# A change to a kernel

A Trainium2 kernel in raw Bass. Each change is traced through the code before it is run; then its result is given, and at the end why.

## The inputs

From the reference program:

~~~python
kernel_name = 'mk_adj_resnorm_d1_adj_r2_10e70f'
_drawn_inputs = setup_inputs
def setup_inputs(seed: int=0):
    np.random.seed(seed)
    _w = jnp.asarray
    def _rec_inputs():
        import jax
        import jax.numpy as jnp
        _gk = jax.random.key(seed)
        x = 7.22e-05 + 1 * jax.random.normal(jax.random.fold_in(_gk, 1), (64, 128, 256), jnp.float32)
        _a = jax.random.bernoulli(jax.random.fold_in(_gk, 2), 0.125, (128, 128))
        _a = jnp.logical_or(_a, jnp.swapaxes(_a, -1, -2))
        _a = jnp.logical_or(_a, jnp.eye(128, dtype=bool))
        _af = _a.astype(jnp.float32)
        _af = _af * jax.random.uniform(jax.random.fold_in(_gk, 3), (128, 128), jnp.float32, 0.05, 0.00390622)
        adj = _af
        return (x, adj)
    x, adj = _rec_inputs()
    def _L0_gnn_setup():
        import jax, jax.numpy as jnp
        import numpy as np
        B, N, D, T = (64, 128, 256, 3)
        def _lin(v, W, b):
            return jnp.einsum('...i,oi->...o', v, W) + b
        key = jax.random.key(seed)
        ks = jax.random.split(key, 12)
        s2 = 1.0 / np.sqrt(2 * D)
        s1 = 1.0 / np.sqrt(D)
        return {'x': jax.random.normal(ks[0], (B, N, D), jnp.float32), 'in_mat': jax.random.uniform(ks[1], (N, N), jnp.float32) / N, 'out_mat': jax.random.uniform(ks[2], (N, N), jnp.float32) / N, 'w3_w': jax.random.normal(ks[3], (D, 2 * D), jnp.float32) * s2, 'w3_b': jnp.zeros((D,), jnp.float32), 'u3_w': jax.random.normal(ks[4], (D, D), jnp.float32) * s1, 'u3_b': jnp.zeros((D,), jnp.float32), 'w4_w': jax.random.normal(ks[5], (D, 2 * D), jnp.float32) * s2, 'w4_b': jnp.zeros((D,), jnp.float32), 'w5_w': jax.random.normal(ks[6], (D, 2 * D), jnp.float32) * s2, 'w5_b': jnp.zeros((D,), jnp.float32), 'u5_w': jax.random.normal(ks[7], (D, D), jnp.float32) * s1, 'u5_b': jnp.zeros((D,), jnp.float32)}
    _L0_gnn_all = _L0_gnn_setup()
    _L0_gnn_in = {k: v for k, v in _L0_gnn_all.items() if k in ('w3_w', 'w3_b', 'u3_w', 'u3_b', 'w4_w', 'w4_b', 'w5_w', 'w5_b', 'u5_w', 'u5_b')}
    del _L0_gnn_all
    return {'x': x, 'adj': adj, 'L0_gnn_w3_w': _L0_gnn_in['w3_w'], 'L0_gnn_w3_b': _L0_gnn_in['w3_b'], 'L0_gnn_u3_w': _L0_gnn_in['u3_w'], 'L0_gnn_u3_b': _L0_gnn_in['u3_b'], 'L0_gnn_w4_w': _L0_gnn_in['w4_w'], 'L0_gnn_w4_b': _L0_gnn_in['w4_b'], 'L0_gnn_w5_w': _L0_gnn_in['w5_w'], 'L0_gnn_w5_b': _L0_gnn_in['w5_b'], 'L0_gnn_u5_w': _L0_gnn_in['u5_w'], 'L0_gnn_u5_b': _L0_gnn_in['u5_b']}
def setup_inputs(seed=0):
    import zlib
    import numpy as np
    out = dict(_drawn_inputs(seed))
    spreads = {'L0_gnn_w3_b': (0.0, 0.442),
     'L0_gnn_u3_b': (0.0, 0.387),
     'L0_gnn_w4_b': (0.0, 0.8),
     'L0_gnn_w5_b': (0.0, 0.1),
     'L0_gnn_u5_b': (0.0, 0.1)}
    factors = {'L0_gnn_w4_w': 3.296}
    for name, (base, spread) in spreads.items():
        noise = np.random.default_rng([zlib.crc32(name.encode()), seed]).standard_normal(out[name].shape)
        drawn = base * np.exp(spread * noise) if base else spread * noise
        out[name] = jnp.asarray(drawn.astype(out[name].dtype))
    for name, factor in factors.items():
        out[name] = (out[name] * factor).astype(out[name].dtype)
    return out
~~~

## The kernel

This version passes the check below. Parts that the changes do not touch are left out, as marked.

~~~python
import math
from contextlib import ExitStack
import concourse.bass as bass
from concourse import mybir
F32 = mybir.dt.float32
F32R = mybir.dt.float32r
ALU = mybir.AluOpType
ACT = mybir.ActivationFunctionType
STEPS = 3
SLOTS = 4
P = 128
EPS = 1e-5
def build(nc, x_rows, first_rows, second_rows, lead, x_cols, w3_t, w4_t, w5_t, u5_t, biases, out_rows):
    N, B, D = out_rows.shape
    ROWS = 512
    GB = ROWS // N
    C = D // P
    HB = GB // 2
    HALF = ROWS // 2
    FR = STEPS * SLOTS
    ROUNDS = B // (GB * SLOTS)
    BLK = 32
    QUADS = P // BLK
    LINE = C * GB * BLK
    WIDE = QUADS * LINE
    DMA = 16
    assert N == P and C == 2 and GB == 4 and ROUNDS * GB * SLOTS == B
    turned_h = [nc.dram_tensor(f"turned_h{k}", [P, QUADS, LINE], F32).ap() for k in range(2)]
    turned_a = nc.dram_tensor("turned_a", [P, QUADS, LINE], F32).ap()
    ctx = ExitStack()
    with ctx:
        def sb(name, shape, dt=F32):
            return ctx.enter_context(nc.sbuf_tensor(name, shape, dt))
        def ps(name):
            return ctx.enter_context(nc.psum_tensor(name, [P, 2, ROWS], F32))
        def sem(name):
            return ctx.enter_context(nc.semaphore(name))
        ident = sb("ident", [P, P])
# ... lines 39 to 52 left out
        BZ, BR, BV = range(3)
        xT = [lead_in[:, C * D:].rearrange("p (c r) -> p c r", c=C)]
        xT += [sb(f"xT{q}", [P, C, ROWS]) for q in range(1, SLOTS)]
        hT = [sb(f"hT{q}", [P, C, ROWS]) for q in range(SLOTS)]
        hn = [sb(f"hn{q}", [P, QUADS, C, GB, BLK]) for q in range(SLOTS)]
        stats = [sb(f"stats{q}", [P, GB, 6]) for q in range(SLOTS)]
        meanvar = [sb(f"meanvar{q}", [P, GB, 2]) for q in range(SLOTS)]
        var_eps = [sb(f"var_eps{q}", [P, GB]) for q in range(SLOTS)]
        neg_mean = [sb(f"neg_mean{q}", [P, GB]) for q in range(SLOTS)]
        rstd = [sb(f"rstd{q}", [P, GB]) for q in range(SLOTS)]
# ... lines 63 to 83 left out
        dz = sb("dz", [P, C, ROWS])
        ps_v, ps_a = ps("ps_v"), ps("ps_a")
        ps_g = [ps(f"ps_g{k}") for k in range(2)]
        def f32(t):
            return t.bitcast(F32)
        def half(t, h):
            return t[:, :, h * HALF:(h + 1) * HALF]
        def by_chunk(bank):
            return bank.rearrange("p (c r) -> p c r", c=C)
        def flat(t):
            return t.rearrange("p f c b i -> p (f c b i)")
        def by_block(t):
            return t[:, :, :].rearrange("p q (x i) -> p q x i", i=BLK)
        def quads_first(t):
            return t[:, :, :].rearrange("p c (b q s) -> p q (c b) s", q=QUADS, s=BLK)
        def by_batch(bank):
            return bank.rearrange("p (b d) -> p b d", b=HB)
# ... lines 101 to 112 left out
        xh_ready = [sem(f"xh_ready{q}") for q in range(SLOTS)]
# ... lines 114 to 118 left out
        rstd_ready = [sem(f"rstd_ready{q}") for q in range(SLOTS)]
        shift_ready = [sem(f"shift_ready{q}") for q in range(SLOTS)]
        normed = [sem(f"normed{q}") for q in range(SLOTS)]
# ... lines 122 to 145 left out
        tail_zpre, tail_z, tail_zd, tail_h = sem("tail_zpre"), sem("tail_z"), sem("tail_zd"), sem("tail_h")
# ... lines 147 to 152 left out
        def frames(i, j):
            return FR * i + (j + 1)
        def moves(i, j):
            return QUADS * DMA * (STEPS * i + j // SLOTS + 1)
        def parks(i, j):
            return DMA * (FR // 2 * i + j // 2 + 1)
        def turn(i, q):
            return SLOTS // 2 * i + (q // 2 + 1)
        def split_aggregates(i, j):
            return FR * i + (j - 1)
        def rows_loads(i, q):
            return DMA * (turn(i, q) - 1)
        def after(i, j, n):
            return (i, j + n) if j + n < FR else (i + 1, j + n - FR)
        def xT_loads(i, q):
            return DMA * (i if q == 0 else i + 1)
        def frame_before(i, j):
            return (i, j - 1) if j > 0 else (i - 1, FR - 1)
        def two_before(i, j):
            return (i, j - 2) if j >= 2 else (i - 1, j - 2 + FR)
        def h_of(j):
            return xT[j] if j < SLOTS else hT[j % SLOTS]
        PREPARED = (W4, W5, W3, U5)
        SUMMED = {W4: 1, W5: 2, W3: 4}
        def weight(k):
            return square[k - U3] if k in (U3, U5) else wsum[k]
        def y_bank(q, b):
            if q == SLOTS - 2:
                return by_batch(ps_a[:, b // HB, :])[:, b % HB, :]
            if b < HB:
                return ps_g[0][:, b, 0:D]
            return ps_v[:, b - HB, 0:D]
        block = ctx.enter_context(nc.Block())
        @block.sync
        def _(sp):
            def load_cols(i, q):
                sp.dma_start(xT[q][:, :, :], x_cols[bass.ds(SLOTS * i + q, 1), :, :, :]
                             .rearrange("g p c r -> p (g c) r")).then_inc(xT_loaded[q], DMA)
            def load_rows(i, q):
                sp.dma_start(flat(x_in[q % 2][:, :, :, :, :]),
                             x_rows[bass.ds(SLOTS * i + q, 1), :, :].rearrange("g p x -> p (g x)"))\
                  .then_inc(x_loaded[q % 2], DMA)
            def reload_rows(i, q):
                oi, oq = (i, q - 2) if q >= 2 else (i - 1, q + 2)
                sp.wait_ge(hn_lo_ready, split_aggregates(oi, oq))
                load_rows(i, q)
            def park_h(i, j):
                sp.wait_ge(hb_ready, frames(i, j))
                sp.dma_start(turned_h[j % 2], hb[j % 2][:, :, :]).then_inc(hb_parked[j % 2], DMA)
            def move_h(i, j):
                sp.wait_ge(hb_parked[j % 2], parks(i, j))
                for n in range(QUADS):
                    sp.dma_start(hn[j % SLOTS][n * BLK:(n + 1) * BLK, :, :, :, :].rearrange("r f c b i -> r f (c b i)"),
                                 turned_h[j % 2][:, n, :].rearrange("(f r) x -> r f x", f=QUADS))\
                      .then_inc(moved[j % SLOTS], DMA)
            def park_a(i, j):
                sp.wait_ge(ab_ready, split_aggregates(i, j))
                sp.dma_start(turned_a, ab[:, :, :]).then_inc(ab_parked, DMA)
            def move_a(i, j, first=False):
                sp.wait_ge(ab_parked, DMA * split_aggregates(i, j))
                if not first:
                    sp.wait_ge(a_lo_ready, 2 * frames(*frame_before(i, j)))
                for f in range(QUADS):
                    sp.dma_start(aT[f * BLK:(f + 1) * BLK, :, :],
                                 turned_a[:, f, :].rearrange("(n r) x -> r n x", n=QUADS)).then_inc(a_moved, DMA)
            def store(i, q):
                sp.wait_ge(normed[q], GB * (i + 1))
                sp.dma_start(out_rows[:, bass.ds((SLOTS * i + q) * GB, GB), :],
                             y[q % 2][:, :, :]).then_inc(stored[q % 2], DMA)
            def frame(i, j, carry, refill, second=True):
                if refill and j == FR - 1:
                    reload_rows(i + 1, 2)
                elif carry and j == 0:
                    reload_rows(i, 3)
                bi, bj = frame_before(i, j)
# ... lines 228 to 231 left out
                if second:
                    park_a(*after(i, j, 2))
                    move_a(*after(i, j, 2))
                if (carry or j > 0) and refill and bj >= FR - SLOTS:
                    load_cols(bi + 1, bj % SLOTS)
                if refill and j in (4, 5):
                    reload_rows(i + 1, j - 4)
            for k in range(2):
                sp.sem_inc(stored[k], DMA)
            wide_in = [w3_t, w4_t, w5_t]
            def load_wide(k):
                sp.dma_start(wide[k][:, :, :, :], wide_in[k]).then_inc(w_loaded[k], DMA)
            sp.wait_ge(neg_half_ready, 1)
            sp.dma_start(xT[0][:, 1, :], x_cols[0, :, 1, :]).then_inc(xT_first[1], DMA)
            load_wide(W4)
            sp.dma_start(bias_in[:, :, :], biases).then_inc(bias_loaded, DMA)
# ... lines 248 to 258 left out
            EARLY = SLOTS
            for j in range(1, EARLY):
                frame(0, j, False, False)
            with sp.Fori(1, ROUNDS) as i:
                for j in range(EARLY, FR):
                    frame(i - 1, j, True, True)
                for j in range(EARLY):
                    frame(i, j, True, True)
            last = ROUNDS - 1
            for j in range(EARLY, FR - 1):
                frame(last, j, True, False, second=j + 2 < FR)
            for q in (0, 1, 2):
                store(last, q)
            for hf in range(2):
                for b in range(hf * HB, (hf + 1) * HB):
                    sp.wait_ge(tail_normed[b], 1)
                sp.dma_start(out_rows[:, B - GB + hf * HB:B - GB + (hf + 1) * HB, :],
                             y_tail[:, hf * HB:(hf + 1) * HB, :]).then_inc(tail_stored, DMA)
            sp.wait_ge(stored[0], DMA * (SLOTS // 2 * ROUNDS + 1))
            sp.wait_ge(stored[1], DMA * (SLOTS // 2 * ROUNDS))
            sp.wait_ge(tail_stored, DMA * 2)
        @block.tensor
        def _(pe):
            def product(dst, lhs_hi, lhs_lo, rhs_hi, rhs_lo, first, last):
                nc.tensor.matmul(dst, lhs_lo, rhs_hi, start=first, stop=False, skip_group_check=True)
                nc.tensor.matmul(dst, lhs_hi, rhs_lo, start=False, stop=False, skip_group_check=True)
                return nc.tensor.matmul(dst, lhs_hi, rhs_hi, start=False, stop=last, skip_group_check=True)
            def dense(dst, k, oc, hi, lo, start, stop):
                for kc in range(C):
                    cols = slice(oc * P, (oc + 1) * P)
                    done = product(dst[:, oc, :], wt_hi[k][:, kc, cols], wt_lo[k][:, kc, cols],
                                   hi[:, kc, :], lo[:, kc, :], start and kc == 0, stop and kc == C - 1)
                return done
            def first_aggregate(j):
                pe.wait_ge(rows_second if j == 1 else rows_first, DMA)
                for hf in range(2):
                    bank = by_chunk(ps_a[:, hf, :])
                    for bb in range(HB):
                        b = hf * HB + bb
                        for c in range(C):
                            done = nc.tensor.matmul(bank[:, c, bb * N:(bb + 1) * N],
                                                    x_first[j][:, b, c * P:(c + 1) * P],
                                                    adjT[:, :], start=True, stop=True)
                    done.then_inc(a_ready, 1)
            def aggregate(i, j, first=False):
                pe.wait_ge(hn_hi_ready, split_aggregates(i, j))
                pe.wait_ge(hn_lo_ready, split_aggregates(i, j))
                if first:
                    pe.wait_ge(adj_lo_ready, 1)
                    pe.wait_ge(a_lo_ready, 2 * frames(0, 1))
                else:
                    pe.wait_ge(ab_ready, split_aggregates(*frame_before(i, j)))
                for k in range(2):
                    cols = slice(k * ROWS, (k + 1) * ROWS)
                    product(ps_a[:, k, :], adjT_hi[:, :], adjT_lo[:, :], hn_hi[:, cols], hn_lo[:, cols],
                            True, True).then_inc(a_ready, 1)
            def u_product(i, j):
                pe.wait_ge(hT_hi_ready, C * frames(i, j))
                pe.wait_ge(hT_lo_ready, C * frames(i, j))
                for oc in range(C):
                    dense(ps_g[j % 2], U3, oc, hT_hi, hT_lo, True, False)
            def update_product(i, j, carry):
                if carry or j >= 2:
                    pe.wait_ge(z_ready, C * frames(*two_before(i, j)))
                u_product(i, j)
            def gate_r(i, j):
                pe.wait_ge(a_hi_ready, 2 * frames(i, j))
                pe.wait_ge(a_lo_ready, 2 * frames(i, j))
                for oc in range(C):
                    dense(ps_g[j % 2], W4, oc, aT_hi, aT_lo, False, True).then_inc(rpre_ready, 1)
            def gate_z(i, j):
                for oc in range(C):
                    pe.wait_ge(r_ready, C * frames(i, j) - 1 + oc)
                    dense(ps_g[j % 2], W3, oc, aT_hi, aT_lo, False, True).then_inc(zpre_ready, 1)
            def value(i, j, carry):
                for oc in range(C):
                    if carry or j > 0:
                        pe.wait_ge(d_ready, C * frames(*frame_before(i, j)) - 1 + oc)
                    dense(ps_v, W5, oc, aT_hi, aT_lo, True, False)
            def second_half(i, j, carry):
                gate_r(i, j)
                value(i, j, carry)
                if j < FR - 1:
                    gate_z(i, j)
            def candidate(i, j):
                pe.wait_ge(rh_hi_ready, C * frames(i, j))
                pe.wait_ge(rh_lo_ready, C * frames(i, j))
                for oc in range(C):
                    dense(ps_v, U5, oc, rh_hi, rh_lo, False, True).then_inc(vpre_ready, 1)
            def weight_ready(k):
                pe.wait_ge(wt_hi_ready, PREPARED.index(k) + 1)
                pe.wait_ge(wt_lo_ready, PREPARED.index(k) + 1)
            def part(dst, w, k, oc, kc, state, start, stop):
                return nc.tensor.matmul(dst[:, oc, :], w[k][:, kc, oc * P:(oc + 1) * P], state[:, kc, :],
                                        start=start, stop=stop, skip_group_check=True)
            def first_u():
                pe.wait_ge(u3_hi_ready, 1)
# ... lines 356 to 362 left out
                for kc in range(C):
                    pe.wait_ge(hT_lo_ready, kc + 1)
                    for oc in range(C):
                        part(ps_g[0], wt_hi, U3, oc, kc, hT_lo, False, False)
            def first_dense(dst, k, start, stop, done):
                pe.wait_ge(wt_hi_ready, PREPARED.index(k) + 1)
                pe.wait_ge(a_hi_ready, 2)
                for kc in range(C):
                    for oc in range(C):
                        part(dst, wt_hi, k, oc, kc, aT_hi, start and kc == 0, False)
                pe.wait_ge(a_lo_ready, 2)
                for kc in range(C):
# ... lines 375 to 377 left out
                for oc in range(C):
                    for kc in range(C):
                        end = part(dst, wt_lo, k, oc, kc, aT_hi, False, stop and kc == C - 1)
                    if done:
                        end.then_inc(done, 1)
            def keep_warm(n):
                for _ in range(n):
                    nc.tensor.transpose(ps_g[0][:, 0, 0:P], ident[:, :], ident[:, :])
            def first_round():
                pe.wait_ge(ident_ready, 1)
# ... lines 388 to 395 left out
                update_product(0, 1, False)
                weight_ready(U5)
                candidate(0, 0)
                aggregate(0, 2, first=True)
                for j in range(1, FR - 2):
                    frame(0, j, False)
                second_half(0, FR - 2, False)
            def frame(i, j, carry):
                second_half(i, j, carry)
                update_product(*after(i, j, 1), carry)
                aggregate(*after(i, j, 2))
                candidate(i, j)
            first_round()
            with nc.Fori(1, ROUNDS, engines=(pe.engine,), hint_back_edge=True) as i:
                update_product(i - 1, FR - 1, True)
                aggregate(i, 0)
                candidate(i - 1, FR - 2)
                second_half(i - 1, FR - 1, True)
                gate_z(i - 1, FR - 1)
                update_product(i, 0, True)
                aggregate(i, 1)
                candidate(i - 1, FR - 1)
                for j in range(FR - 2):
                    frame(i, j, True)
                second_half(i, FR - 2, True)
            last = ROUNDS - 1
            candidate(last, FR - 2)
            update_product(last, FR - 1, True)
            gate_r(last, FR - 1)
            def output(q, c, dst):
                for b in range(GB):
                    done = nc.tensor.transpose(by_batch(dst[:, b // HB, :])[:, b % HB, c * P:(c + 1) * P],
                                               hT[q][:, c, b * N:(b + 1) * N], ident[:, :])
                    if c == C - 1 and b % HB == HB - 1:
                        done.then_inc(y_transposed, 1)
            def last_gate_z(oc, hf):
                rows = slice(hf * HALF, (hf + 1) * HALF)
                for kc in range(C):
                    cols = slice(oc * P, (oc + 1) * P)
                    done = product(ps_g[1][:, oc, rows], wt_hi[W3][:, kc, cols], wt_lo[W3][:, kc, cols],
                                   aT_hi[:, kc, rows], aT_lo[:, kc, rows], False, kc == C - 1)
                done.then_inc(tail_zpre, 1)
            def last_output(c):
                for b in range(HB):
                    done = nc.tensor.transpose(y_bank(SLOTS - 1, b)[:, c * P:(c + 1) * P],
                                               hT[SLOTS - 1][:, c, b * N:(b + 1) * N], ident[:, :])
                if c == C - 1:
                    done.then_inc(y_transposed, 1)
            def last_part(source, c, start, stop):
                whole = nc.tensor.matmul(y_bank(SLOTS - 1, HB), source[:, c, HB * N:(HB + 1) * N],
                                         centring[:, (1 - c) * P:(3 - c) * P],
                                         start=start, stop=stop, skip_group_check=True)
                if stop:
                    whole.then_inc(y_transposed, 1)
                done = nc.tensor.matmul(y_bank(SLOTS - 1, GB - 1)[:, c * P:(c + 1) * P],
                                        source[:, c, (GB - 1) * N:GB * N], ident[:, :],
                                        start=start, stop=stop, skip_group_check=True)
                if stop:
                    done.then_inc(y_transposed, 1)
            pe.wait_ge(a_lo_ready, 2 * frames(last, FR - 1))
            for c in range(C):
                pe.wait_ge(h_ready, C * frames(last, FR - 2) - 1 + c)
                output(SLOTS - 2, c, ps_a)
            value(last, FR - 1, True)
            candidate(last, FR - 1)
            pe.wait_ge(r_ready, C * frames(last, FR - 1))
            for hf in range(2):
                for oc in range(C):
                    if hf == 1:
                        pe.wait_ge(tail_z, oc + 1)
                    last_gate_z(oc, hf)
            pe.wait_ge(z_ready, C * frames(last, FR - 2))
            for c in range(C):
                pe.wait_ge(tail_h, c + 1)
                last_output(c)
            pe.wait_ge(d_ready, C * frames(last, FR - 1))
            pe.wait_ge(xh_ready[SLOTS - 1], last + 1)
            pe.wait_ge(centring_ready, 1)
            last_part(xT[SLOTS - 1], C - 1, True, False)
            pe.wait_ge(tail_h, 3)
            last_part(hT[SLOTS - 1], 0, False, False)
            pe.wait_ge(tail_zd, 2 * C)
            last_part(dz, C - 1, False, True)
        @block.scalar
        def _(act):
            def first_a_high(j, hf):
                act.wait_ge(a_ready, 2 * frames(0, j) - 1 + hf)
                nc.scalar.copy(half(aT_hi, hf), by_chunk(ps_a[:, hf, :])).then_inc(a_hi_ready, 1)
            def a_high(i, j):
                act.wait_ge(a_moved, QUADS * DMA * split_aggregates(i, j))
                nc.scalar.copy(quads_first(aT_hi), by_block(aT)).then_inc(a_hi_ready, 2)
            def hn_high(i, j):
                if j < SLOTS:
                    act.wait_ge(x_loaded[j % 2], rows_loads(i, j))
                    src = x_in[j % 2]
                else:
                    act.wait_ge(moved[j % SLOTS], moves(i, j - SLOTS))
                    src = hn[j % SLOTS]
                nc.scalar.copy(hn_hi[:, :], flat(src[:, :, :, :, :])).then_inc(hn_hi_ready, 1)
            def h_high(i, j, c, first=False):
                if first:
                    act.wait_ge(xT_first[c], DMA)
                elif j < SLOTS:
                    act.wait_ge(xT_loaded[j], xT_loads(i, j))
                else:
                    act.wait_ge(h_ready, C * frames(i, j - SLOTS) - 1 + c)
                nc.scalar.copy(hT_hi[:, c, :], h_of(j)[:, c, :]).then_inc(hT_hi_ready, 1)
            def tanh_v(i, j):
                for oc in range(C):
                    act.wait_ge(vpre_ready, C * frames(i, j) - 1 + oc)
                    nc.scalar.activation(ps_v[:, oc, :], ps_v[:, oc, :], ACT.Tanh,
                                         bias=bias[:, BV, oc:oc + 1]).then_inc(v_ready, 1)
            def normalise(i, q):
                act.wait_ge(shift_ready[q], i + 1)
                act.wait_ge(stored[q % 2], DMA * turn(i, q))
                for b in range(GB):
                    nc.scalar.activation(y[q % 2][:, b, :].rearrange("p (c f i) -> p f c i", c=C, f=QUADS),
                                         hn[q][:, :, :, b, :], ACT.Identity, bias=shift[q][:, b:b + 1],
                                         scale=rstd[q][:, b:b + 1]).then_inc(normed[q], 1)
                act.wait_ge(normed[q], GB * (i + 1))
                act.dma_start(out_rows[:, bass.ds((SLOTS * i + q) * GB, GB), :],
                              y[q % 2][:, :, :]).then_inc(stored[q % 2], DMA)
            def frame(i, j, carry, following, second, first=False):
                if carry or j > 0:
                    tanh_v(*frame_before(i, j))
                for oc in range(C):
                    if following and not first:
                        h_high(*following, oc)
                    act.wait_ge(rpre_ready, C * frames(i, j) - 1 + oc)
                    nc.scalar.activation(r_sb[:, oc, :], ps_g[j % 2][:, oc, :], ACT.Sigmoid,
                                         bias=bias[:, BR, oc:oc + 1]).then_inc(r_ready, 1)
                    if first and oc == 0:
                        weight_high(W3)
                if second and not first:
                    hn_high(*second)
                for oc in range(C):
# ... lines 532 to 536 left out
                for oc in range(C):
                    act.wait_ge(zpre_ready, C * frames(i, j) - 1 + oc)
                    if (carry or j >= 2) and oc == 0:
                        act.wait_ge(zd_ready, C * frames(i, j - 2))
                    nc.scalar.activation(z[j % 2][:, oc, :], ps_g[j % 2][:, oc, :], ACT.Sigmoid,
# ... lines 542 to 551 left out
                if j == FR - 1:
                    normalise(i, 0)
                elif carry and j < SLOTS - 1:
                    normalise(i - 1, j + 1)
            def weight_high(k):
                if k in SUMMED:
                    act.wait_ge(wsum_ready, SUMMED[k])
                else:
                    act.wait_ge(w_loaded[k], DMA)
                nc.scalar.copy(wt_hi[k][:, :, :], weight(k)[:, :, :]).then_inc(wt_hi_ready, 1)
# ... lines 562 to 573 left out
            for j in range(1, FR - 2):
                frame(0, j, False, (0, j + 1), (0, j + 2))
            with act.Fori(1, ROUNDS) as i:
                frame(i - 1, FR - 2, True, (i - 1, FR - 1), (i, 0))
                frame(i - 1, FR - 1, True, (i, 0), (i, 1))
                for j in range(FR - 2):
                    frame(i, j, True, (i, j + 1), (i, j + 2))
            last = ROUNDS - 1
            frame(last, FR - 2, True, (last, FR - 1), None)
            j = FR - 1
            def scale(q, b):
                act.wait_ge(shift_ready[q], ROUNDS)
                if b == 0:
                    act.wait_ge(stored[q % 2], DMA * turn(last, q))
                if q == SLOTS - 2:
                    nc.scalar.activation(y[q % 2][:, b, :], y_bank(q, b), ACT.Identity, bias=shift[q][:, b:b + 1],
                                         scale=rstd[q][:, b:b + 1]).then_inc(normed[q], 1)
                else:
                    nc.scalar.activation(y[q % 2][:, b, :].rearrange("p (c f i) -> p f c i", c=C, f=QUADS),
                                         hn[q][:, :, :, b, :], ACT.Identity, bias=shift[q][:, b:b + 1],
                                         scale=rstd[q][:, b:b + 1]).then_inc(normed[q], 1)
            def last_tanh(frame_of, oc):
                act.wait_ge(vpre_ready, C * frames(last, frame_of) - 1 + oc)
                nc.scalar.activation(ps_v[:, oc, :], ps_v[:, oc, :], ACT.Tanh,
                                     bias=bias[:, BV, oc:oc + 1]).then_inc(v_ready, 1)
            tanh_v(last, j - 1)
            for oc in range(C):
                scale(0, oc)
                act.wait_ge(rpre_ready, C * frames(last, j) - 1 + oc)
                nc.scalar.activation(r_sb[:, oc, :], ps_g[1][:, oc, :], ACT.Sigmoid,
                                     bias=bias[:, BR, oc:oc + 1]).then_inc(r_ready, 1)
            scale(0, 2)
            for oc in range(C):
                act.wait_ge(rh_ready, C * frames(last, j) - 1 + oc)
                nc.scalar.copy(rh_hi[:, oc, :], rh[:, oc, :]).then_inc(rh_hi_ready, 1)
            scale(0, 3)
            for b in range(HB):
                scale(1, b)
            last_tanh(j, 0)
            last_tanh(j, 1)
            for hf in range(2):
                for oc in range(C):
                    rows = slice(hf * HALF, (hf + 1) * HALF)
                    act.wait_ge(tail_zpre, C * hf + oc + 1)
                    nc.scalar.activation(z[1][:, oc, rows], ps_g[1][:, oc, rows], ACT.Sigmoid,
                                         bias=bias[:, BZ, oc:oc + 1]).then_inc(tail_z, 1)
                if hf == 0:
                    scale(2, 0)
            for b in range(1, GB):
                scale(2, b)
            q = SLOTS - 1
            def centre(b):
                act.wait_ge(neg_mean_ready[q], last + 1 + b // HB)
                nc.scalar.activation(y_tail[:, b, :], y_bank(q, b), ACT.Identity,
                                     bias=neg_mean[q][:, b:b + 1]).then_inc(tail_centred[b // HB], 1)
            def scale_centred(b):
                act.wait_ge(rstd_ready[q], last + 1 + b // HB)
                act.wait_ge(tail_centred[b // HB], 1)
                nc.scalar.activation(y_tail[:, b, :], y_tail[:, b, :], ACT.Identity,
                                     scale=rstd[q][:, b:b + 1]).then_inc(tail_normed[b], 1)
            act.wait_ge(y_transposed, 4)
            nc.scalar.activation(y_tail[:, HB, :], y_bank(q, HB), ACT.Square, scale=1.0 / math.sqrt(D),
                                 accum_out=meanvar[q][:, HB, 1:2]).then_inc(tail_variance, 1)
            centre(0)
            scale_centred(0)
            act.wait_ge(rstd_ready[q], last + 2)
            act.wait_ge(tail_variance, 1)
            nc.scalar.activation(y_tail[:, HB, :], y_bank(q, HB), ACT.Identity,
                                 scale=rstd[q][:, HB:HB + 1]).then_inc(tail_normed[HB], 1)
        @block.vector
        def _(dve):
            def statistics(i, q):
                dve.wait_ge(moved[q], moves(i, FR - SLOTS + q))
                for b in range(GB):
                    nc.vector.bn_stats(stats[q][:, b, :], hn[q][:, :, :, b, :]).then_inc(stats_ready[q], 1)
                dve.wait_ge(stats_ready[q], GB * (i + 1))
                dve.sem_inc(dve_passed, 1)
                for b in range(GB):
                    nc.vector.bn_aggr(meanvar[q][:, b, :], stats[q][:, b, :]).then_inc(meanvar_ready[q], 1)
            def transpose_blocks(i, j, again):
                dve.wait_ge(h_ready, C * frames(i, j))
                if again:
                    bi, bj = (i, j - 2) if j >= 2 else (i - 1, j - 2 + FR)
                    dve.wait_ge(moved[bj % SLOTS], moves(bi, bj))
                nc.vector.transpose(by_block(hb[j % 2]), quads_first(hT[j % SLOTS])).then_inc(hb_ready, 1)
            def transpose_a(i, j, first=False):
                dve.wait_ge(a_ready, 2 * frames(i, j))
                if not first:
                    dve.wait_ge(a_moved, QUADS * DMA * split_aggregates(*frame_before(i, j)))
                nc.vector.transpose(ab[:, :, :].rearrange("p q x -> p (q x)"),
                                    ps_a[:, :, :].rearrange("p k x -> p (k x)")).then_inc(ab_ready, 1)
            def first_a_low(j, hf):
                dve.wait_ge(a_hi_ready, 2 * frames(0, j) - 1 + hf)
                nc.vector.tensor_tensor(half(aT_lo, hf), by_chunk(ps_a[:, hf, :]), f32(half(aT_hi, hf)),
                                        ALU.subtract).then_inc(a_lo_ready, 1)
            def a_low(i, j):
                dve.wait_ge(a_hi_ready, 2 * frames(i, j))
                nc.vector.tensor_tensor(quads_first(aT_lo), by_block(aT), f32(quads_first(aT_hi)),
                                        ALU.subtract).then_inc(a_lo_ready, 2)
            def hn_low(i, j):
                dve.wait_ge(hn_hi_ready, split_aggregates(i, j))
                src = x_in[j % 2] if j < SLOTS else hn[j % SLOTS]
                nc.vector.tensor_tensor(hn_lo[:, :], flat(src[:, :, :, :, :]), f32(hn_hi[:, :]),
                                        ALU.subtract).then_inc(hn_lo_ready, 1)
            def add_x(i, j):
                q = j % SLOTS
                dve.wait_ge(h_ready, C * frames(i, j))
                nc.vector.tensor_tensor(xT[q][:, :, :], xT[q][:, :, :], hT[q][:, :, :],
                                        ALU.add).then_inc(xh_ready[q], 1)
            def v_minus_h(i, j, c):
                dve.wait_ge(v_ready, C * frames(i, j) - 1 + c)
                nc.vector.tensor_tensor(dz[:, c, :], ps_v[:, c, :], h_of(j)[:, c, :],
                                        ALU.subtract).then_inc(d_ready, 1)
            def times_z(i, j, c):
                dve.wait_ge(d_ready, C * frames(i, j) - 1 + c)
                nc.vector.tensor_tensor(dz[:, c, :], dz[:, c, :], z[j % 2][:, c, :],
                                        ALU.mult).then_inc(zd_ready, 1)
            def new_h(i, j, c):
                dve.wait_ge(zd_ready, C * frames(i, j) - 1 + c)
                base = h_of(j)
                if j >= FR - SLOTS:
                    base = xT[j % SLOTS]
                    dve.wait_ge(xh_ready[j % SLOTS], i + 1)
                nc.vector.tensor_tensor(hT[j % SLOTS][:, c, :], dz[:, c, :], base[:, c, :],
                                        ALU.add).then_inc(h_ready, 1)
            def times_r(i, j, c):
                dve.wait_ge(r_ready, C * frames(i, j) - 1 + c)
                nc.vector.tensor_tensor(rh[:, c, :], r_sb[:, c, :], h_of(j)[:, c, :],
                                        ALU.mult).then_inc(rh_ready, 1)
            def rh_low(i, j, c):
                dve.wait_ge(rh_hi_ready, C * frames(i, j) - 1 + c)
                nc.vector.tensor_tensor(rh_lo[:, c, :], rh[:, c, :], f32(rh_hi[:, c, :]),
                                        ALU.subtract).then_inc(rh_lo_ready, 1)
            def h_low(i, j, c):
                dve.wait_ge(hT_hi_ready, C * frames(i, j) - 1 + c)
                nc.vector.tensor_tensor(hT_lo[:, c, :], h_of(j)[:, c, :], f32(hT_hi[:, c, :]),
                                        ALU.subtract).then_inc(hT_lo_ready, 1)
            def frame(i, j, carry, following, second, first=False, final=False):
                before = carry or j > 0
# ... lines 713 to 720 left out
                for c in range(C):
                    times_r(i, j, c)
                    if first and c == 0:
                        weight_low(W3)
                if final:
                    transpose_blocks(bi, bj, True)
                    rh_low(i, j, 0)
                    rh_low(i, j, 1)
                if following and not first:
                    for c in range(C):
                        h_low(*following, c)
                if second and not first:
                    hn_low(*second)
                if not final:
                    rh_low(i, j, 0)
                    rh_low(i, j, 1)
                if first:
# ... lines 738 to 741 left out
                    nc.vector.tensor_tensor(adjT_lo[:, :], adjT[:, :], f32(adjT_hi[:, :]),
                                            ALU.subtract).then_inc(adj_lo_ready, 1)
                    for hf in range(2):
                        first_a_low(1, hf)
                    hn_low(*second)
                if before and following and not final:
                    transpose_blocks(bi, bj, carry or bj >= 2)
                if final:
                    statistics(i, 0)
                if following and not first:
                    a_low(*following)
                if final:
                    return
                if j >= FR - 2:
                    statistics(i, j - (FR - 2))
                elif carry and j < SLOTS - 2:
                    statistics(i - 1, j + 2)
                if before and SLOTS <= bj < 2 * SLOTS:
                    add_x(bi, bj)
                if second:
                    transpose_a(*second, first=first)
            def sum_halves(k):
                dve.wait_ge(w_loaded[k], DMA)
                nc.vector.tensor_tensor(wsum[k][:, :, :], wide[k][:, 0, :, :], wide[k][:, 1, :, :],
                                        ALU.add).then_inc(wsum_ready, 1)
            def subtract_r():
                dve.wait_ge(wsum_ready, SUMMED[W3] - 1)
                nc.vector.tensor_tensor(wsum[W3][:, :, :], wsum[W3][:, :, :], wsum[W4][:, :, :],
                                        ALU.subtract).then_inc(wsum_ready, 1)
            def weight_low(k):
                dve.wait_ge(wt_hi_ready, PREPARED.index(k) + 1)
                nc.vector.tensor_tensor(wt_lo[k][:, :, :], weight(k)[:, :, :], f32(wt_hi[k][:, :, :]),
                                        ALU.subtract).then_inc(wt_lo_ready, 1)
            dve.wait_ge(lead_loaded, DMA)
            nc.vector.tensor_copy(wt_hi[U3][:, :, :], square[0][:, :, :]).then_inc(u3_hi_ready, 1)
            dve.wait_ge(u3_hi_ready, 1)
            nc.vector.tensor_tensor(wt_lo[U3][:, :, :], square[0][:, :, :], f32(wt_hi[U3][:, :, :]),
                                    ALU.subtract).then_inc(u3_lo_ready, 1)
            h_low(0, 0, 0)
            sum_halves(W4)
# ... lines 782 to 794 left out
            for j in range(1, FR - 2):
                frame(0, j, False, (0, j + 1), (0, j + 2))
            with dve.Fori(1, ROUNDS) as i:
                frame(i - 1, FR - 2, True, (i - 1, FR - 1), (i, 0))
                frame(i - 1, FR - 1, True, (i, 0), (i, 1))
                for j in range(FR - 2):
                    frame(i, j, True, (i, j + 1), (i, j + 2))
            last = ROUNDS - 1
            frame(last, FR - 2, True, (last, FR - 1), None, final=True)
            j = FR - 1
            v_minus_h(last, j - 1, 0)
            times_z(last, j - 1, 0)
            v_minus_h(last, j - 1, 1)
            new_h(last, j - 1, 0)
            times_z(last, j - 1, 1)
            new_h(last, j - 1, 1)
            def row_stats(q, b):
                nc.vector.bn_stats(stats[q][:, b, :], hn[q][:, :, :, b, :]).then_inc(stats_ready[q], 1)
            def last_aggr(q, batches):
                for b in batches:
                    nc.vector.bn_aggr(meanvar[q][:, b, :], stats[q][:, b, :]).then_inc(meanvar_ready[q], 1)
            def row_of_bank(q, b):
                nc.vector.bn_stats(stats[q][:, b, :], y_bank(q, b)).then_inc(stats_ready[q], 1)
            def bank_stats(q, hf):
                dve.wait_ge(y_transposed, 2 * (q - (SLOTS - 2)) + hf + 1)
                for b in range(hf * HB, (hf + 1) * HB):
                    row_of_bank(q, b)
            def bank_aggr(q, hf):
                dve.wait_ge(stats_ready[q], GB * last + HB * (hf + 1))
                last_aggr(q, range(hf * HB, (hf + 1) * HB))
            dve.wait_ge(moved[1], moves(last, FR - SLOTS + 1))
            for b in range(GB - 1):
                row_stats(1, b)
            times_r(last, j, 0)
            row_stats(1, GB - 1)
            dve.wait_ge(stats_ready[1], GB * ROUNDS)
            last_aggr(1, range(GB))
            times_r(last, j, 1)
            rh_low(last, j, 0)
            rh_low(last, j, 1)
            for hf in range(2):
                bank_stats(SLOTS - 2, hf)
            for hf in range(2):
                bank_aggr(SLOTS - 2, hf)
            def minus_h(c, rows, done):
                dve.wait_ge(v_ready, C * frames(last, j) - 1 + c)
                nc.vector.tensor_tensor(dz[:, c, rows], ps_v[:, c, rows], hT[SLOTS - 1][:, c, rows],
                                        ALU.subtract).then_inc(done, 1)
            def last_times_z(c, hf):
                rows = slice(hf * HALF, (hf + 1) * HALF)
                dve.wait_ge(tail_z, C * hf + c + 1)
                nc.vector.tensor_tensor(dz[:, c, rows], dz[:, c, rows], z[1][:, c, rows], ALU.mult).then_inc(tail_zd, 1)
            def add_base(c, hf=0):
                rows = slice(hf * HALF, (hf + 1) * HALF)
                dve.wait_ge(tail_zd, C * hf + c + 1)
                dve.wait_ge(xh_ready[SLOTS - 1], last + 1)
                nc.vector.tensor_tensor(hT[SLOTS - 1][:, c, rows], dz[:, c, rows], xT[SLOTS - 1][:, c, rows],
                                        ALU.add).then_inc(tail_h, 1)
            dve.wait_ge(rstd_ready[1], ROUNDS)
            dve.wait_ge(stored[1], DMA * turn(last, 1))
            for b in range(HB, GB):
                nc.vector.tensor_scalar(y[1][:, b, :].rearrange("p (c f i) -> p f c i", c=C, f=QUADS),
                                        hn[1][:, :, :, b, :], meanvar[1][:, b, 0:1], rstd[1][:, b:b + 1],
                                        ALU.subtract, ALU.mult).then_inc(normed[1], 1)
            minus_h(0, slice(0, ROWS), d_ready)
            minus_h(1, slice(0, ROWS), d_ready)
            dve.wait_ge(d_ready, C * frames(last, j) - 1)
            last_times_z(0, 0)
            add_base(0)
            dve.wait_ge(d_ready, C * frames(last, j))
            last_times_z(1, 0)
            add_base(1)
            last_times_z(0, 1)
            add_base(0, 1)
            last_times_z(1, 1)
            q = SLOTS - 1
            dve.wait_ge(y_transposed, 3)
            row_of_bank(q, 0)
            row_of_bank(q, 1)
            for hf in range(2):
                part = slice(hf * HB, (hf + 1) * HB)
                if hf == 0:
                    bank_aggr(q, hf)
                    dve.wait_ge(meanvar_ready[q], GB * last + HB)
                else:
                    dve.wait_ge(y_transposed, 5)
                    row_of_bank(q, GB - 1)
                    dve.wait_ge(stats_ready[q], GB * ROUNDS - 1)
                    last_aggr(q, (GB - 1,))
                    dve.wait_ge(meanvar_ready[q], GB * ROUNDS - 1)
                    dve.wait_ge(tail_variance, 1)
                nc.vector.tensor_scalar(var_eps[q][:, part], meanvar[q][:, part, 1], EPS, None,
                                        ALU.add).then_inc(var_eps_ready[q], 1)
            dve.wait_ge(rstd_ready[q], last + 1)
            nc.vector.tensor_scalar(y_tail[:, 1, :], y_bank(q, 1), meanvar[q][:, 1, 0:1], rstd[q][:, 1:2],
                                    ALU.subtract, ALU.mult).then_inc(tail_normed[1], 1)
            nc.vector.tensor_scalar(y_tail[:, 3, :], y_bank(q, 3), meanvar[q][:, 3, 0:1], None,
                                    ALU.subtract).then_inc(tail_centred_last, 1)
            dve.wait_ge(tail_centred_last, 1)
            dve.wait_ge(rstd_ready[q], last + 2)
            nc.vector.tensor_scalar(y_tail[:, 3, :], y_tail[:, 3, :], rstd[q][:, 3:4], None,
                                    ALU.mult).then_inc(tail_normed[3], 1)
        @block.gpsimd
        def _(pool):
            def scale_and_shift(i, q, part=slice(0, GB), nth=1, in_loop=True):
                pool.wait_ge(meanvar_ready[q], GB * i + part.stop)
                if in_loop:
                    pool.sem_inc(pool_passed, 1)
                nc.gpsimd.tensor_scalar(var_eps[q][:, part], meanvar[q][:, part, 1], EPS, None,
                                        ALU.add).then_inc(var_eps_ready[q], 1)
                nc.gpsimd.tensor_scalar(neg_mean[q][:, part], meanvar[q][:, part, 0], -1.0, None,
                                        ALU.mult).then_inc(neg_mean_ready[q], 1)
                pool.wait_ge(var_eps_ready[q], i + nth)
                nc.gpsimd.tensor_tensor(rstd[q][:, part], var_eps[q][:, part], neg_half[:, part],
                                        ALU.pow).then_inc(rstd_ready[q], 1)
                pool.wait_ge(rstd_ready[q], i + nth)
                pool.wait_ge(neg_mean_ready[q], i + nth)
                nc.gpsimd.tensor_tensor(shift[q][:, part], neg_mean[q][:, part], rstd[q][:, part],
                                        ALU.mult).then_inc(shift_ready[q], 1)
            nc.gpsimd.memset(ident[:, :], 0.0).then_inc(ident_zero, 1)
            pool.wait_ge(ident_zero, 1)
            nc.gpsimd.affine_select(out=ident[:, :], in_=ident[:, :], compare_op=ALU.not_equal, fill=1.0,
                                    base=0, pattern=[[-1, P]], channel_multiplier=1).then_inc(ident_ready, 1)
            nc.gpsimd.memset(neg_half[:, :], -0.5).then_inc(neg_half_ready, 1)
# ... lines 919 to 921 left out
            nc.gpsimd.affine_select(out=centring[:, P:2 * P], in_=centring[:, P:2 * P], compare_op=ALU.not_equal,
                                    fill=1.0 - 1.0 / D, base=0, pattern=[[-1, P]],
                                    channel_multiplier=1).then_inc(centring_ready, 1)
            with pool.Fori(1, ROUNDS) as i:
                for q in range(SLOTS):
                    scale_and_shift(i - 1, q)
            last = ROUNDS - 1
            for q in (0, 1, 2):
                scale_and_shift(last, q, in_loop=False)
            q = SLOTS - 1
            for hf in range(2):
                part = slice(hf * HB, (hf + 1) * HB)
                if hf == 0:
                    pool.wait_ge(meanvar_ready[q], GB * last + HB)
                    nc.gpsimd.tensor_scalar(neg_mean[q][:, part], meanvar[q][:, part, 0], -1.0, None,
                                            ALU.mult).then_inc(neg_mean_ready[q], 1)
                pool.wait_ge(var_eps_ready[q], last + hf + 1)
                nc.gpsimd.tensor_tensor(rstd[q][:, part], var_eps[q][:, part], neg_half[:, part],
                                        ALU.pow).then_inc(rstd_ready[q], 1)
def kernel(**inputs):
    import numpy as np
# ... lines 943 to 945 left out
    B, N, D = x.shape
    C, GB, QUADS, BLK = D // P, 4, 4, 32
    def w(name):
        return np.asarray(inputs[f"L0_gnn_{name}_w"])
    def features_first(a, parts):
        return a.T.reshape(parts, C, P, D).transpose(2, 0, 1, 3)
# ... lines 952 to 967 left out
    for name, a in laid.items():
        a = np.ascontiguousarray(a)
        arrays[f"in_{name}"] = a
        args.append(nc.dram_tensor(f"in_{name}", a.shape, mybir.dt.from_np(a.dtype), kind="ExternalInput").ap())
    args.append(nc.dram_tensor("out", (N, B, D), F32, kind="ExternalOutput").ap())
# ... lines 973 to 976 left out
~~~

## The check

Each version is built for the chip and then run in the instruction-level simulator with its race detector on. The run must end, and the outputs must be finite and agree with the reference within bounds. A version can fail by a data race, a semaphore race, a deadlock, NaN or inf, wrong values, a read of memory that it has not written, or a refusal by the build. The simulator fills memory that was never written with NaN and refuses most reads of bytes that still belong to an earlier tile.

## Change 1, to the kernel above

~~~diff
--- before.py
+++ after.py
@@ -435,11 +435,12 @@
                     done = product(ps_g[1][:, oc, rows], wt_hi[W3][:, kc, cols], wt_lo[W3][:, kc, cols],
                                    aT_hi[:, kc, rows], aT_lo[:, kc, rows], False, kc == C - 1)
                 done.then_inc(tail_zpre, 1)
-            def last_output(c):
+            def last_output(source, c, start, stop):
                 for b in range(HB):
-                    done = nc.tensor.transpose(y_bank(SLOTS - 1, b)[:, c * P:(c + 1) * P],
-                                               hT[SLOTS - 1][:, c, b * N:(b + 1) * N], ident[:, :])
-                if c == C - 1:
+                    done = nc.tensor.matmul(y_bank(SLOTS - 1, b)[:, c * P:(c + 1) * P],
+                                            source[:, c, b * N:(b + 1) * N], ident[:, :],
+                                            start=start, stop=stop, skip_group_check=True)
+                if stop and c == C - 1:
                     done.then_inc(y_transposed, 1)
             def last_part(source, c, start, stop):
                 whole = nc.tensor.matmul(y_bank(SLOTS - 1, HB), source[:, c, HB * N:(HB + 1) * N],
@@ -465,14 +466,16 @@
                         pe.wait_ge(tail_z, oc + 1)
                     last_gate_z(oc, hf)
             pe.wait_ge(z_ready, C * frames(last, FR - 2))
+            pe.wait_ge(xh_ready[SLOTS - 1], last + 1)
             for c in range(C):
-                pe.wait_ge(tail_h, c + 1)
-                last_output(c)
+                last_output(xT[SLOTS - 1], c, c == 0, False)
+            pe.wait_ge(tail_zd, C)
+            for c in range(C):
+                last_output(dz, c, False, True)
             pe.wait_ge(d_ready, C * frames(last, FR - 1))
-            pe.wait_ge(xh_ready[SLOTS - 1], last + 1)
             pe.wait_ge(centring_ready, 1)
             last_part(xT[SLOTS - 1], C - 1, True, False)
-            pe.wait_ge(tail_h, 3)
+            pe.wait_ge(tail_h, 1)
             last_part(hT[SLOTS - 1], 0, False, False)
             pe.wait_ge(tail_zd, 2 * C)
             last_part(dz, C - 1, False, True)
@@ -619,7 +622,7 @@
                                          bias=bias[:, BZ, oc:oc + 1]).then_inc(tail_z, 1)
                 if hf == 0:
                     scale(2, 0)
-            for b in range(1, GB):
+            for b in range(HB, GB):
                 scale(2, b)
             q = SLOTS - 1
             def centre(b):
@@ -836,6 +839,10 @@
                 bank_stats(SLOTS - 2, hf)
             for hf in range(2):
                 bank_aggr(SLOTS - 2, hf)
+            def scale_from_bank(q, b):
+                dve.wait_ge(rstd_ready[q], ROUNDS)
+                nc.vector.tensor_scalar(y[q % 2][:, b, :], y_bank(q, b), meanvar[q][:, b, 0:1], rstd[q][:, b:b + 1],
+                                        ALU.subtract, ALU.mult).then_inc(normed[q], 1)
             def minus_h(c, rows, done):
                 dve.wait_ge(v_ready, C * frames(last, j) - 1 + c)
                 nc.vector.tensor_tensor(dz[:, c, rows], ps_v[:, c, rows], hT[SLOTS - 1][:, c, rows],
@@ -860,10 +867,9 @@
             minus_h(1, slice(0, ROWS), d_ready)
             dve.wait_ge(d_ready, C * frames(last, j) - 1)
             last_times_z(0, 0)
-            add_base(0)
             dve.wait_ge(d_ready, C * frames(last, j))
             last_times_z(1, 0)
-            add_base(1)
+            scale_from_bank(2, 1)
             last_times_z(0, 1)
             add_base(0, 1)
             last_times_z(1, 1)
~~~

### Trace

1. The hunks, in order.
 - PE, `last_output`: fp32 transposes of `hT[3]` become identity matmuls of a passed source, with start/stop flags, into `y_bank(3, b)`, b = 0, 1 (`ps_g[0]` banks 0 and 1). `y_transposed` rises only at stop and c = 1.
 - PE, tail: the wait on `xh_ready[3]` moves up. `xT[3]` then `dz` are summed, with a wait on `tail_zd` >= 2. The wait on `tail_h` goes from 3 to 1.
 - ACT: the loop of `scale(2, b)` goes from b = 1, 2, 3 to b = 2, 3.
 - DVE: new `scale_from_bank`, reading `y_bank(q, b)`, `meanvar`, `rstd`, writing `y[q % 2]`, incrementing `normed[q]`.
 - DVE, tail: `add_base(0)` and `add_base(1)` go; `scale_from_bank(2, 1)` comes in after `last_times_z(1, 0)`.

2. Flags in `ps_g[0]`. For `xT`, c = 0 has start=True and writes columns 0:128 of bank b. That clears the bits of that 2 KiB bank over all four quadrants. c = 1 has start=False on columns 128:256, whose bits are now clear, so it overwrites, as the Trainium skill's PSUM page states for `has_written`. The two `dz` passes have start=False over set bits and add. Does any second start fall in between? b = 0 and b = 1 lie in different banks, so each bank sees one start. The sums are xT + dz in both column halves.

3. Is xT + dz the right value? For j = 11, `new_h` in the passing code takes `base = xT[j % SLOTS]` once `xh_ready` has risen, and `add_base` computed `dz + xT[3]`. `xh_ready[3]` rises once a round in `add_x`, so `last + 1` means `xT[3]` already holds x + h. The moved wait comes before the first `xT[3]` read. The values are equal up to rounding.

4. `dz` timing. `last_times_z(0, 0)` and `last_times_z(1, 0)` raise `tail_zd` to 1 and 2. PE waits `tail_zd` >= C = 2, then reads `dz[:, c, 0:256]` (b*N for b = 0, 1). The later `last_times_z(., 1)` calls write columns 256:512, disjoint. The wait for the earlier users of `ps_g[0]`, `z_ready` >= C * frames(last, 10), remains in front.

5. `tail_h` counts. The only remaining `add_base` is `add_base(0, 1)`, which waits `tail_zd` >= 2*1 + 0 + 1 = 3 and raises `tail_h` to 1. PE waits for 1 and reads `hT[3][:, 0, 256:512]`, exactly the bytes written. No reader of the first half of `hT[3]`'s final value remains: `last_output` no longer names `hT`. `y_transposed` reaches 3 at the `dz` c = 1 stop, then 4 and 5 in `last_part`, matching the waits 3, 4 and 5. Each value is raised by PE alone.

6. Can the DVE be stuck in `scale_from_bank`? It waits `rstd_ready[2]` >= ROUNDS. Pool raises that after `meanvar_ready[2]`, fed by `bank_aggr(2, 0)` and `bank_aggr(2, 1)`, which precede on the DVE queue. Pool's `scale_and_shift(last, 2)` waits for nothing later in DVE order, so there is no cycle.

7. `normed[2]` is now raised three times by ACT and once by DVE in the last round. Can a partial wait be met by the wrong mix? SP's `store(last, 2)` waits GB * ROUNDS, the full total. ACT's earlier waits on `normed[2]` come before its tail sigmoids, and `last_times_z(1, 0)` on DVE has waited `tail_z` >= 2 from those. The DVE increment therefore follows those waits, and the count is sound.

8. Operands of the new instruction: one PSUM tensor `ps_a[:, 0, 256:512]`, [P,1] scalars in fp32, output fp32 in SBUF. This is legal for DVE. `meanvar[2][:, 1]` was written by `bn_aggr`, and `rstd_ready[2]` is behind `meanvar_ready[2]`, so the reads are ordered.

9. The output buffer: q % 2 = 0, so `scale_from_bank(2, 1)` writes `y[0][:, 1, :]`. Who used those bytes last? Batch 1 of slot 0 in the last round, written by ACT `scale(0, 1)`, then read by SP's `store(last, 0)`: wait `normed[0]` >= GB * ROUNDS, DMA out of `y[0][:, :, :]`, `stored[0]` += 16. The free signal for reuse is `stored[0]` >= DMA * turn(last, 2) = 16 * (2*last + 2): one initial increment, two stores per earlier round, and `store(last, 0)`. In the old code ACT had this wait in `scale(2, 0)` (`if b == 0`), and ACT's own order carried it to b = 1.

10. Does DVE get that order some other way? Its waits before the new write:
 - `stored[1]` >= DMA * turn(last, 1) = 16 * (2*last + 1). This is the other buffer's semaphore and covers stores only up to (last - 1, 3).
 - `rstd_ready[1]` and `rstd_ready[2]` from Pool, which never waits on `stored`.
 - `v_ready` and `d_ready`, from tanh and DVE itself.
 - `tail_z` >= 2, raised by the ACT sigmoids of hf = 0. ACT issues these before `scale(2, 0)`, and thus before its wait on `stored[0]` for turn(last, 2).
 The ACT waits ahead of those sigmoids are `scale(0, 0)` with `stored[0]` >= 16 * (2*last + 1), one store short, and `scale(1, 0)` on `stored[1]`. PE waits on no `stored` semaphore. Nothing carries completion of `store(last, 0)` to DVE. The DMA's read of `y[0][:, 1, :]` and the DVE write are unordered.

11. Could elapsed time hide it? Between `scale(0, 3)` and the DVE write lie two scales, two tanhs and two sigmoids, so the transfer may usually be over. That is timing and no semaphore edge; a detector that goes by ordering sees the pair regardless.

12. The PSUM side: `scale_from_bank(2, 1)` reads `ps_a` bank 0, columns 256:512. ACT's `scale(2, 0)` reads `ps_a` bank 0, columns 0:256, right after raising `tail_z` to 2. DVE reaches its read after `last_times_z(1, 0)`, released by that same value. No wait orders the two. The Trainium skill's PSUM page counts two engines reading one bank and quadrant together as a collision, reads against reads included. Before the change ACT made both reads.

13. ACT's remaining loop: b = 2, 3 read `ps_a` bank 1, which DVE has finished with since `bank_stats`; `shift_ready[2]` orders it. `centre(0)` reads `ps_g[0]` bank 0 while DVE's batch 1 is in bank 1, so those are separate.

14. Weighing: accumulation, counts and progress hold. The new DVE write into `y[0]` lacks the `stored[0]` edge on every schedule, and the same instruction also shares a PSUM bank with an unordered ACT read. Both are of one class, an unordered access pair. Values would probably come out right if run, so the race detector is expected to be what stops this version.

Verdict before the run: it fails with a data race (chance of passing: 5 in 100).

### Result

The version failed with a data race.

~~~text
PsumBankConflict: PSUM bank conflict (core 0): DVE READ(ps_a) and the earlier Activation READ(ps_a) both use PSUM bank 2, partitions 0-31, and nothing orders them: the earlier instruction is Activation instruction #651 and engine DVE is only synchronized with Activation instructions through #650.
Prior Instruction I-3527 : ACT Activation wait:S[stored0]>=128 out=[dt.float32@y0_set:[[1024, 128], [1, 256]]] in=[dt.float32@ps_a_set:[[1024, 128], [1, 256]], dt.float32@shift2_set:[[4, 128], [1, 1]], dt.float32@rstd2_set:[[4, 128], [1, 1]], 0] func=ActivationFunctionType.Identity  update:S[normed2]++1
Current Instruction I-4636 : DVE TensorScalarPtr wait:S[rstd_ready2]>=4 out=[dt.float32@y0_set+256:[[1024, 128], [1, 256]]] in=[dt.float32@ps_a_set+256:[[1024, 128], [1, 256]], dt.float32@meanvar2_set+2:[[8, 128], [1, 1]], dt.float32@rstd2_set+1:[[4, 128], [1, 1]]] op0=AluOpType.subtract reverse0=False op1=AluOpType.mult reverse1=False apply_transpose=False is_tensor_scalar_addr=False is_scalar_tensor_tensor=False is_tensor_tensor_scan=False negate_second_output=False  update:S[normed2]++1
~~~

## Trying a fix

Step 12 found the message's pair: `scale(2, 0)` and `scale_from_bank(2, 1)` both read `ps_a` in PSUM bank 2, unordered. Steps 9 and 10 add the missing `stored[0]` edge, at count 128. DVE must wait for `scale(2, 0)` through `normed[2]` >= 13, which supplies both.

~~~diff
--- before.py
+++ after.py
@@ -842,4 +842,5 @@
             def scale_from_bank(q, b):
                 dve.wait_ge(rstd_ready[q], ROUNDS)
+                dve.wait_ge(normed[q], GB * last + 1)
                 nc.vector.tensor_scalar(y[q % 2][:, b, :], y_bank(q, b), meanvar[q][:, b, 0:1], rstd[q][:, b:b + 1],
                                         ALU.subtract, ALU.mult).then_inc(normed[q], 1)
~~~

The thirteenth `normed[2]` increment is that of `scale(2, 0)`, issued after ACT's wait for `stored[0]` >= 128, so its completion orders the bank and the buffer. ACT's next two increments follow the counted one, and DVE's follows its wait. No cycle appears: `store(last, 0)` needs only ACT's earlier scales. ACT's remaining scales use the other bank. A second hidden fault in the new accumulation is the main risk, and looks small. Chance of passing: 90 in 100.

The patched version passed the check.

The pass, in the simulator and not on a chip, confirms that the one wait closes the reported bank conflict and adds no deadlock. It cures the fault and keeps the change, giving up only the overlap of `scale(2, 0)` with `scale_from_bank(2, 1)`. The forecast's "`store(last, 0)` needs only ACT's earlier scales" is too narrow: the store also stands behind SP's earlier frames and their waits.

## Why change 1 failed

The deciding rule is that two engines in one PSUM bank and quadrant need an order, reads included; the message and the Trainium skill's PSUM page agree. Before the change ACT's own queue order protected both reads, and it also carried the wait on `stored[0]`, made at b = 0, to batch 1.

On a chip the fault could do harm to the results: the PSUM page says overlapping reads raise an error and mostly return wrong data. Not run on a chip.

The trace in hindsight. The verdict before the run, a data race, was right. Step 12 decided it: it names the reported pair, the bank and the `tail_z` value that releases DVE too early. Steps 9 and 10 found a second fault, the missing `stored[0]` edge, and step 14 put it first; the message reports only the bank conflict. Step 10's list of DVE waits is not whole: it leaves out, among others, those on `moved[1]`, `r_ready` and `y_transposed`, but none of them carries the completion of `store(last, 0)`, so its conclusion stands. The patched version lacks both faults, since its `normed[2]` wait follows an ACT instruction that has waited for the store. Its pass agrees with steps 2 to 7, that accumulation, `tail_h` and `y_transposed` counts hold. Step 14's guess that values would probably come out right cannot be carried to a chip, where colliding reads mostly return wrong data. Step 8's fp32 output rests on the declaration of `y`, which is left out; the message prints it as float32.

To carry over. When part of a loop over one PSUM bank moves to another engine, check that a semaphore orders it against any part left behind that uses the same bank and quadrant, even if both only read and their columns differ. Check too which waits, such as `if b == 0` on a buffer's store, the old engine's order had carried to the moved part.
